# Final residual sum moved into PSUM accumulation, with the last layer norm's statistics and scaling reading the PSUM banks directly

A Trainium2 kernel in raw Bass, reviewed for correctness before it was run.

## The reference

~~~python
import numpy as np
import jax
import jax.numpy as jnp
def _softmax(x, axis=-1):
    return jax.nn.softmax(x, axis=axis)
def _gelu(x):
    return jax.nn.gelu(x, approximate=True)
def _silu(x):
    return jax.nn.silu(x)
def _sigmoid(x):
    return jax.nn.sigmoid(x)
def _layernorm(x, axis=-1, eps=1e-05):
    m = jnp.mean(x, axis=axis, keepdims=True)
    v = jnp.var(x, axis=axis, keepdims=True)
    return (x - m) / jnp.sqrt(v + eps)
def _scatter_add(tgt, idx, src, axis=0):
    return tgt.at[idx].add(src)
def _segment_sum(src, seg, n):
    return jax.ops.segment_sum(src, seg, n)
kernel_name = 'mk_seq_postln_d1_jaxref_r8_c46488'
def setup_inputs(seed: int=0):
    np.random.seed(seed)
    _w = jnp.asarray
    def _L0_attn_setup():
        import jax, jax.numpy as jnp
        import numpy as np
        B, L, D_MODEL, D_STATE, D_HIDDEN = (4, 512, 128, 32, 512)
        RMIN, RMAX, MAX_PHASE = (0.8, 0.95, 2.0 * np.pi)
        def _lru_scan(lam, Bu):
            lam_b = jnp.broadcast_to(lam, Bu.shape)
            def comb(a, b):
                return (a[0] * b[0], b[0] * a[1] + b[1])
            _, states = jax.lax.associative_scan(comb, (lam_b, Bu), axis=1)
            return states
        def _reference_tuple_inner(x3d, nu_log, theta_log, B_re, B_im, C_re, C_im, D_mat, W1, W2, res_logit):
            lam = jnp.exp(-jnp.exp(nu_log) + 1j * jnp.exp(theta_log))
            gamma = jnp.sqrt(1.0 - jnp.abs(lam) ** 2)
            Bn = gamma[:, None] * (B_re + 1j * B_im)
            Bu = jnp.einsum('bld,nd->bln', x3d.astype(jnp.complex64), Bn)
            states = _lru_scan(lam.astype(jnp.complex64), Bu)
            y = jnp.einsum('bln,mn->blm', states, C_re + 1j * C_im).real + jnp.einsum('bld,md->blm', x3d, D_mat)
            z = jax.nn.gelu(y @ W1) @ W2
            out = x3d + jax.nn.sigmoid(res_logit) * z
            st = states[:, -1]
            return (out, st)
        key = jax.random.key(seed)
        ks = jax.random.split(key, 10)
        u1 = jax.random.uniform(ks[0], (D_STATE,))
        u2 = jax.random.uniform(ks[1], (D_STATE,))
        nu_log = jnp.log(-0.5 * jnp.log(u1 * (RMAX ** 2 - RMIN ** 2) + RMIN ** 2))
        theta_log = jnp.log(MAX_PHASE * u2)
        B_re = jax.random.normal(ks[2], (D_STATE, D_MODEL)) / np.sqrt(2.0 * D_MODEL)
        B_im = jax.random.normal(ks[3], (D_STATE, D_MODEL)) / np.sqrt(2.0 * D_MODEL)
        C_re = jax.random.normal(ks[4], (D_MODEL, D_STATE)) / np.sqrt(D_STATE)
        C_im = jax.random.normal(ks[5], (D_MODEL, D_STATE)) / np.sqrt(D_STATE)
        D_mat = jax.random.normal(ks[6], (D_MODEL, D_MODEL)) / np.sqrt(D_MODEL)
        W1 = jax.random.normal(ks[7], (D_MODEL, D_HIDDEN)) * np.sqrt(2.0 / D_MODEL)
        W2 = jax.random.normal(ks[8], (D_HIDDEN, D_MODEL)) * np.sqrt(2.0 / D_HIDDEN)
        res_logit = jnp.asarray(-1.0, dtype=jnp.float32)
        x3d = jax.random.normal(ks[9], (B, L, D_MODEL), dtype=jnp.float32)
        return {'x3d': x3d, 'nu_log': nu_log, 'theta_log': theta_log, 'B_re': B_re, 'B_im': B_im, 'C_re': C_re, 'C_im': C_im, 'D_mat': D_mat, 'W1': W1, 'W2': W2, 'res_logit': res_logit}
    _L0_attn_in = _L0_attn_setup()
    def _L0_ffn_setup():
        import jax, jax.numpy as jnp
        import numpy as np
        TOP_K = 2
        key = jax.random.key(seed)
        ks = jax.random.split(key, 6)
        B, S, D, E, H = (4, 256, 128, 8, 512)
        x = jax.random.normal(ks[0], (B, S, D), dtype=jnp.float32)
        Wg = jax.random.normal(ks[1], (D, E), dtype=jnp.float32) * 0.02
        W1 = jax.random.normal(ks[2], (E, D, H), dtype=jnp.float32) * 0.02
        b1 = jnp.zeros((E, H), dtype=jnp.float32)
        W2 = jax.random.normal(ks[3], (E, H, D), dtype=jnp.float32) * 0.02
        b2 = jnp.zeros((E, D), dtype=jnp.float32)
        return {'x': x, 'Wg': Wg, 'W1': W1, 'b1': b1, 'W2': W2, 'b2': b2}
    _L0_ffn_in = _L0_ffn_setup()
    _d = {'L0_attn_x3d': _L0_attn_in['x3d'], 'L0_attn_nu_log': _L0_attn_in['nu_log'], 'L0_attn_theta_log': _L0_attn_in['theta_log'], 'L0_attn_B_re': _L0_attn_in['B_re'], 'L0_attn_B_im': _L0_attn_in['B_im'], 'L0_attn_C_re': _L0_attn_in['C_re'], 'L0_attn_C_im': _L0_attn_in['C_im'], 'L0_attn_D_mat': _L0_attn_in['D_mat'], 'L0_attn_W1': _L0_attn_in['W1'], 'L0_attn_W2': _L0_attn_in['W2'], 'L0_attn_res_logit': _L0_attn_in['res_logit'], 'L0_ffn_Wg': _L0_ffn_in['Wg'], 'L0_ffn_W1': _L0_ffn_in['W1'], 'L0_ffn_b1': _L0_ffn_in['b1'], 'L0_ffn_W2': _L0_ffn_in['W2'], 'L0_ffn_b2': _L0_ffn_in['b2']}
    _x0 = _d['L0_attn_x3d']
    _d['L0_attn_x3d'] = jax.random.normal(jax.random.fold_in(jax.random.key(seed), 1), (16, 256, 128), dtype=_x0.dtype)
    del _x0
    return _d
def reference(L0_attn_x3d, L0_attn_nu_log, L0_attn_theta_log, L0_attn_B_re, L0_attn_B_im, L0_attn_C_re, L0_attn_C_im, L0_attn_D_mat, L0_attn_W1, L0_attn_W2, L0_attn_res_logit, L0_ffn_Wg, L0_ffn_W1, L0_ffn_b1, L0_ffn_W2, L0_ffn_b2):
    def _L0_attn_ref(x3d, nu_log, theta_log, B_re, B_im, C_re, C_im, D_mat, W1, W2, res_logit):
        import jax, jax.numpy as jnp
        import numpy as np
        B, L, D_MODEL, D_STATE, D_HIDDEN = (4, 512, 128, 32, 512)
        RMIN, RMAX, MAX_PHASE = (0.8, 0.95, 2.0 * np.pi)
        def _lru_scan(lam, Bu):
            lam_b = jnp.broadcast_to(lam, Bu.shape)
            def comb(a, b):
                return (a[0] * b[0], b[0] * a[1] + b[1])
            _, states = jax.lax.associative_scan(comb, (lam_b, Bu), axis=1)
            return states
        def _reference_tuple_inner(x3d, nu_log, theta_log, B_re, B_im, C_re, C_im, D_mat, W1, W2, res_logit):
            lam = jnp.exp(-jnp.exp(nu_log) + 1j * jnp.exp(theta_log))
            gamma = jnp.sqrt(1.0 - jnp.abs(lam) ** 2)
            Bn = gamma[:, None] * (B_re + 1j * B_im)
            Bu = jnp.einsum('bld,nd->bln', x3d.astype(jnp.complex64), Bn)
            states = _lru_scan(lam.astype(jnp.complex64), Bu)
            y = jnp.einsum('bln,mn->blm', states, C_re + 1j * C_im).real + jnp.einsum('bld,md->blm', x3d, D_mat)
            z = jax.nn.gelu(y @ W1) @ W2
            out = x3d + jax.nn.sigmoid(res_logit) * z
            st = states[:, -1]
            return (out, st)
        return _reference_tuple_inner(x3d, nu_log, theta_log, B_re, B_im, C_re, C_im, D_mat, W1, W2, res_logit)[0]
    def _L0_ffn_ref(x, Wg, W1, b1, W2, b2):
        import jax, jax.numpy as jnp
        import numpy as np
        TOP_K = 2
        B, S, D = x.shape
        E = Wg.shape[1]
        xf = x.reshape(-1, D)
        T = xf.shape[0]
        logits = xf @ Wg
        probs = jax.nn.softmax(logits, axis=-1)
        weights, indices = jax.lax.top_k(probs, TOP_K)
        cw = jnp.zeros((T, E), dtype=x.dtype).at[jnp.arange(T)[:, None], indices].set(weights)
        out = jnp.zeros_like(xf)
        for e in range(E):
            h = jax.nn.gelu(xf @ W1[e] + b1[e], approximate=False)
            y = h @ W2[e] + b2[e]
            out = out + y * cw[:, e:e + 1]
        return out.reshape(B, S, D)
    x = L0_attn_x3d
    x = _layernorm(x + _L0_attn_ref(x, L0_attn_nu_log, L0_attn_theta_log, L0_attn_B_re, L0_attn_B_im, L0_attn_C_re, L0_attn_C_im, L0_attn_D_mat, L0_attn_W1, L0_attn_W2, L0_attn_res_logit), axis=-1)
    x = _layernorm(x + _L0_ffn_ref(x, L0_ffn_Wg, L0_ffn_W1, L0_ffn_b1, L0_ffn_W2, L0_ffn_b2), axis=-1)
    return x
_drawn_inputs = setup_inputs
def setup_inputs(seed=0):
    import zlib
    import numpy as np
    out = dict(_drawn_inputs(seed))
    spreads = {'L0_ffn_b1': (0.0, 0.8), 'L0_ffn_b2': (0.0, 0.36)}
    factors = {'L0_ffn_W1': 4.673, 'L0_ffn_W2': 4.239}
    for name, (base, spread) in spreads.items():
        noise = np.random.default_rng([zlib.crc32(name.encode()), seed]).standard_normal(out[name].shape)
        drawn = base * np.exp(spread * noise) if base else spread * noise
        out[name] = jnp.asarray(drawn.astype(out[name].dtype))
    for name, factor in factors.items():
        out[name] = (out[name] * factor).astype(out[name].dtype)
    return out
~~~

## The kernel before

This version passed the check below.

Parts that the change does not touch are left out, as marked.

~~~python
from contextlib import ExitStack
import concourse.bass as bass
from concourse import mybir
P = 128
F32 = mybir.dt.float32
F32R = mybir.dt.float32r
U32 = mybir.dt.uint32
I32 = mybir.dt.int32
ALU = mybir.AluOpType
ACT = mybir.ActivationFunctionType
AX_X = mybir.AxisListType.X
D = 128
NS = 32
H = 512
HB = H // P
E = 8
CHUNK = 512
QT = CHUNK // P
ROW = D + 2
EPS = 1e-5
ROUND = 1.5 * 2.0**23
ROUND15 = 1.5 * 2.0**8
TWO_PI = 6.283185
BIG = 3.0e38
PARTS = (3, 5)
SQ = 3
SLOTS = SQ * P
ROUTE1 = 1
PIECES = (0, 6, 10, 13, 16)
PADS = 6
FB = 4
YO = 21
def wait(eng, sem, value):
    if isinstance(value, int) and value <= 0:
        return
    eng.wait_ge(sem, value)
def build(nc, x, nu_log, theta_log, B_re, B_im, C_re, C_im, D_mat, W1, W2, res_logit,
          Wg, FW1, fb1, FW2, fb2, out):
    NSEQ, S, _ = x.shape
    T = NSEQ * S
    NCH = T // CHUNK
    NT = T // P
# ... lines 43 to 47 left out
    MT = sum(slots)
    MMAX = max(slots)
    NTP = max(tiles)
# ... lines 51 to 54 left out
    with ctx:
        def sb(name, shape, dt=F32):
            return ctx.enter_context(nc.sbuf_tensor(name, shape, dt))
        def sem(name):
            return ctx.enter_context(nc.semaphore(name))
        slots_d = nc.dram_tensor("slots_d", [MT * SLOTS, ROW], F32, kind="Internal").ap()
        results_d = nc.dram_tensor("results_d", [2 * T + MT * SLOTS, D], F32, kind="Internal").ap()
        bank = [ctx.enter_context(nc.psum_tensor(f"bank{i}", [P, 512], F32)) for i in range(8)]
        XT_PS, BU_PS, Y_PS, Z_PS, R_PS, LG_PS = bank[0], bank[1], bank[2], bank[5], bank[6], bank[7]
        H_PS = [bank[3], bank[4]]
        XTB_PS, ZB_PS, YB_PS = bank[0], [bank[1], bank[2]], [bank[5], bank[6]]
        ident = sb("ident", [P, P])
        ones = sb("ones", [P, P])
        before = sb("before", [P, P])
# ... lines 69 to 85 left out
        turn = sb("turn", [P, 4])
        late = sb("late", [P, 4 * CHUNK])
        early = sb("early", [P, max(4 * P + 2 * NS + S, 2 * NTP * (2 * E + 1) + MMAX * E)])
        steps = early[:, 4 * P + 2 * NS:4 * P + 2 * NS + S]
        ph, ph2 = (late[:, n * CHUNK:(n + 1) * CHUNK].rearrange("p (a s) -> p a s", a=2) for n in range(2))
        cs = sb("cs", [P, 2, S])
        tin = sb("tin", [P, S])
# ... lines 93 to 103 left out
        wgc = sb("wgc", [P, E])
        fst = late[:, 2 * CHUNK:4 * CHUNK].rearrange("p (a h) -> p a h", a=2)
        fw = sb("fw", [P, E, 4 * H], F32R)
        fbias = sb("fbias", [P, E, HB + 1])
        buse = sb("buse", [P, 2, HB + 1])
        work = sb("work", [P, max(YO * SLOTS, 11 * CHUNK)])
        pt, ut, qc, qs = (work[:, n * CHUNK:(n + 1) * CHUNK] for n in range(4))
        xr = work[:, 4 * CHUNK:6 * CHUNK].rearrange("p (k q d) -> p k q d", k=2, q=QT)
        xt32 = work[:, 6 * CHUNK:9 * CHUNK].rearrange("p (k n) -> p k n", k=3)
        aw_st = work[:, 9 * CHUNK:11 * CHUNK].rearrange("p (a h) -> p a h", a=2)
        yo = work[:, 0:YO * SLOTS].rearrange("p (m q d) -> p m q d", m=YO, q=SQ)
        xt_h, xt_l = sb("xt_h", [P, 2, CHUNK], F32R), sb("xt_l", [P, 2, CHUNK], F32R)
        y_h, y_l = sb("y_h", [P, CHUNK], F32R), sb("y_l", [P, CHUNK], F32R)
        h32 = sb("h32", [P, 2, CHUNK])
        h_h, h_l = sb("h_h", [P, HB, CHUNK], F32R), sb("h_l", [P, HB, CHUNK], F32R)
        rt = sb("rt", [P, CHUNK])
        st6 = sb("st6", [P, QT, 6])
        mv = sb("mv", [P, QT, 2])
# ... lines 122 to 127 left out
        lg = sb("lg", [P, NT, E])
        m12 = sb("m12", [P, 2, NTP])
        s12 = sb("s12", [P, 2, NTP])
        n = NTP * E
        oh = late[:, 0:2 * n].rearrange("p (k t e) -> p k t e", k=2, e=E)
        lg2, dst = (late[:, i * n:(i + 1) * n].rearrange("p (t e) -> p t e", e=E) for i in (2, 3))
        hits, incl = (late[:, i * n:(i + 1) * n] for i in (4, 5))
        eq, sc = (early[:, i * n:(i + 1) * n].rearrange("p (t e) -> p t e", e=E) for i in range(2))
        dk = sb("dk", [P, 2, NTP])
        slot_i = sb("slot_i", [P, 2, NT], U32)
        xin, xex = (early[:, 2 * n + i * NTP * (E + 1):2 * n + (i + 1) * NTP * (E + 1)] for i in range(2))
        den = sb("den", [P, NTP])
        rden = sb("rden", [P, NTP])
        cnt = sb("cnt", [P, 8, E])
        at = 2 * n + 2 * NTP * (E + 1)
        cmp = early[:, at:at + MMAX * E].rearrange("p (m e) -> p m e", e=E)
        ej = sb("ej", [P, MMAX])
        expert = sb("expert", [P, MT + 2])
        pair = sb("pair", [P, MT])
        experts = sb("experts", [P, MT], I32)
        ht_h = [h_h[:, b, 0:SLOTS] for b in range(HB)]
        ht_l = [h_l[:, b, 0:SLOTS] for b in range(HB)]
        xb = late[:, 4 * CHUNK - 2 * SQ * ROW:].rearrange("p (k q r) -> p k q r", k=2, q=SQ)
        xbt_h = [xt_h[:, k, 0:SLOTS] for k in range(2)]
        xbt_l = [xt_l[:, k, 0:SLOTS] for k in range(2)]
        yt = rt
        wslot = sb("wslot", [P, MT * SQ])
        dest = sb("dest", [P, MT * SQ], U32)
        sent = rows[:, 1].rearrange("p t r -> p (t r)")
        def y01(c):
            place, at = (sent, c) if c < PARTS[0] else (work, c - PARTS[0])
            return place[:, 2 * at * CHUNK:2 * (at + 1) * CHUNK].rearrange("p (a n) -> p a n", a=2)
        r3 = late[:, 0:FB * CHUNK].rearrange("p (k q d) -> p k q d", k=FB, q=QT)
        res = fw[:, :, :].rearrange("p e h -> p (e h)")[:, 0:NCH * CHUNK].bitcast(F32).rearrange("p (c q d) -> p c q d", c=NCH, q=QT)
        FQ = FB * QT
        f_st6 = early[:, 0:6 * FQ].rearrange("p (k q n) -> p k q n", k=FB, q=QT)
        f_mv = early[:, 6 * FQ:8 * FQ].rearrange("p (k q n) -> p k q n", k=FB, q=QT)
        f_var, f_nmean, f_rstd, f_nmr = (early[:, n * FQ:(n + 1) * FQ].rearrange("p (k q) -> p k q", k=FB) for n in range(8, 12))
        SUM_PS = [bank[i] for i in (1, 2, 0, 3, 4, 7)]
        names = """zero_ready const_ready par_loaded b_loaded aw_loaded
            exps_ready negnu_ready decay_ready om_ready gam_ready dve_link pool_link ones_ready sig_exp cs_ready
            tables_ready cc_ready setup_t setup_sb w_ready wgm_ready wgc_ready fw_hi fw_lo
            xT_ready xt_sb x_lo bu_ready p_ready u_ready q_ready y_ready y_hi y_lo
            pre_a h_act hh_ready hl_ready z_ready r_ready st_ready mv_ready ve_ready rstd_ready nmr_ready
            rt_ready row0_ready row1_ready lg_ready lg_sb
            hits_ready rank_ready rank_sb xin_ready xex_ready routed route_ready
            dispatched0 dispatched1 prefilled bias_loaded biasT_ready fbias_ready
            xTb_ready meta_ready w1use_ready w2use_ready xb_hi xb_lo preb_ready gelu_b hbh_ready hbh1_ready hbl_ready
            zb_ready yt_ready yT_ready yo_ready
            f_sum f_r f_st f_mv f_ve f_rstd f_nmr f_res f_res_last""".split()
        sm = {n: sem(n) for n in names}
        xr_loaded = [sem(f"xr_loaded{i}") for i in range(2)]
        fst_loaded = [sem(f"fst_loaded{i}") for i in range(2)]
        xb_loaded = [sem(f"xb_loaded{i}") for i in range(2)]
        kept = MT - YO
        GROUP = kept // 3
        assert kept % 3 == 0 and slots[0] <= kept
        returned = [sem(f"returned{i}") for i in range(4)]
        y0_loaded = [sem(f"y0_loaded{i}") for i in range(NCH)]
        y1_loaded = [sem(f"y1_loaded{i}") for i in range(NCH)]
        stored = sem("stored")
        NFW = 2 * E
        def pieces(c):
            return range(*PIECES[c:c + 2]) if c + 1 < len(PIECES) else range(0)
        def fw_src(n):
            return FW1[n] if n < E else FW2[n - E].rearrange("(c p) d -> p c d", p=P)
        def fw_stage(n):
            return fst[:, n % 2, :]
        def fw_stage_in(n):
            return fst[:, n % 2, :] if n < E else fst[:, n % 2, :].rearrange("p (c d) -> p c d", c=HB)
        def fw_dst(n, part):
            place = 2 * (n // E) + part
            return fw[:, n % E, place * H:(place + 1) * H]
        def wait_loaded(eng, g, k):
            eng.wait_ge(xb_loaded[k], 8 * (g - k) + 16)
        block = ctx.enter_context(nc.Block())
        @block.sync
        def _(sp):
            def over_states(src):
                return bass.AP(tensor=src.tensor, offset=0, ap=[[0, 4], [1, NS], [1, 1]])
            sp.dma_start(logs[:, 0:1], over_states(theta_log)).then_inc(sm["par_loaded"], 16)
            sp.dma_start(logs[:, 1:2], over_states(nu_log)).then_inc(sm["par_loaded"], 16)
# ... lines 210 to 264 left out
            def results(c):
                src = results_d[0:2 * T, :].rearrange("(a c q p) d -> c a p q d", a=2, q=QT, p=P)[c]
                for a in range(2):
                    sp.dma_start(y01(c)[:, a].rearrange("p (q d) -> p q d", q=QT), src[a]).then_inc((y0_loaded, y1_loaded)[a][c], 16)
            for i in range(3):
                sp.wait_ge(returned[i], 16 * SQ * GROUP)
# ... lines 271 to 275 left out
            for c in range(NCH):
                sp.wait_ge(sm["f_res"], c + 1)
                if c == NCH - 1:
                    sp.wait_ge(sm["f_res_last"], 1)
                sp.dma_start(out_t[c], res[:, c]).then_inc(stored, 16)
            sp.wait_ge(stored, 16 * NCH)
            sp.wait_ge(sm["prefilled"], 16 * PADS)
        @block.gpsimd
        def _(pool):
            pool.memset(ident[:], 0.0).then_inc(sm["pool_link"], 1)
            pool.memset(base_e[:], 2.718281828459045)
            pool.memset(minus[:], -1.0)
            pool.memset(halves[:], 0.5)
            pool.memset(mhalves[:], -0.5).then_inc(sm["pool_link"], 1)
            pool.iota(steps[:], [[1, S]], base=0, channel_multiplier=0, allow_small_or_imprecise_dtypes=True).then_inc(sm["const_ready"], 1)
            pool.wait_ge(sm["par_loaded"], 16 * 3)
            pool.wait_ge(sm["pool_link"], 2)
# ... lines 293 to 296 left out
            pool.tensor_tensor(decay[:], base_e[:, 0:1], negnu[:], ALU.pow).then_inc(sm["decay_ready"], 1)
            pool.affine_select(out=ident[:], in_=ident[:], compare_op=ALU.not_equal, fill=1.0, base=0,
                               pattern=[[-1, P]], channel_multiplier=1).then_inc(sm["const_ready"], 1)
            pool.wait_ge(sm["om_ready"], 1)
# ... lines 301 to 311 left out
            pool.affine_select(out=before[:], in_=ones[:], compare_op=ALU.is_gt, fill=0.0, base=0,
                               pattern=[[1, P]], channel_multiplier=-1).then_inc(sm["const_ready"], 1)
            pool.iota(rev[:], [[-1, E]], base=E, channel_multiplier=0, allow_small_or_imprecise_dtypes=True)
            pool.iota(tok[:], [[P, NT]], base=0, channel_multiplier=1, allow_small_or_imprecise_dtypes=True)
            pool.iota(dump[:], [[P, MT * SQ]], base=2 * T, channel_multiplier=1, allow_small_or_imprecise_dtypes=True)
            pool.iota(jio[:], [[1, MMAX]], base=0, channel_multiplier=0, allow_small_or_imprecise_dtypes=True)
            pool.memset(restart[:, :].rearrange("p (e t) -> p e t", e=E)[:, :, 0:1], 0.0).then_inc(sm["const_ready"], 1)
            def weights(n):
# ... lines 320 to 343 left out
            for c in range(NCH + 2):
                if c > routed:
                    if c == routed + 1:
                        pool.wait_ge(sm["prefilled"], 16 * PADS)
                        pool.wait_ge(sm["routed"], 1)
                        pool.wait_ge(sm["row1_ready"], PARTS[0])
                    last = min(4 * (c - routed) - 2, tiles[0])
                    for i in range(first, last):
                        dispatch(0, i)
                    first = last
                if c >= 2:
                    norm(c - 2)
# ... lines 356 to 363 left out
            def final_norm(c, k):
                pool.wait_ge(sm["f_mv"], QT * c + QT)
                wait(pool, sm["f_res"], c + 1 - FB)
                pool.tensor_tensor(f_var[:, k], f_mv[:, k, :, 1], epss[:, 4:8], ALU.add).then_inc(sm["f_ve"], 1)
                pool.tensor_tensor(f_nmean[:, k], f_mv[:, k, :, 0], minus[:], ALU.mult)
                pool.wait_ge(sm["f_ve"], c + 1)
                pool.tensor_tensor(f_rstd[:, k], f_var[:, k], mhalves[:], ALU.pow).then_inc(sm["f_rstd"], 1)
                pool.wait_ge(sm["f_rstd"], c + 1)
                pool.tensor_tensor(f_nmr[:, k], f_nmean[:, k], f_rstd[:, k], ALU.mult).then_inc(sm["f_nmr"], 1)
            for c in range(NCH):
                final_norm(c, c % FB)
        @block.scalar
        def _(act):
# ... lines 377 to 382 left out
            def rows_of(c):
                act.wait_ge(sm["nmr_ready"], c + 1)
                for q in range(QT):
                    i = QT * c + q
                    last = act.activation(rows[:, 0, i, 0:D], R_PS[:, q * D:(q + 1) * D], ACT.Identity, bias=nmr[:, q:q + 1], scale=rstd[:, i:i + 1])
                last.then_inc(sm["row0_ready"], 1)
                act.wait_ge(sm["row0_ready"], c + 1)
                act.copy(rows[:, 1, QT * c:QT * (c + 1), 0:D], rows[:, 0, QT * c:QT * (c + 1), 0:D]).then_inc(sm["row1_ready"], 1)
# ... lines 391 to 421 left out
            for a, b, src, sign in ((0, 0, cre, 1.0), (0, 1, cim, -1.0), (1, 0, cim, -1.0), (1, 1, cre, -1.0)):
                places = cc[:, a, :].rearrange("p (r b n) -> p r b n", r=2, b=2)[:, :, b, :]
                act.activation(places, src[:, :].rearrange("p (a n) -> p a n", a=1).to_broadcast([P, 2, NS]),
                               ACT.Copy, scale=sign).then_inc(sm["cc_ready"], 1)
            x_copy(0)
            act.wait_ge(sm["tables_ready"], 1)
            act.activation(cs[:, :, :].rearrange("p a s -> p (a s)"), ph[:, :, :].rearrange("p a s -> p (a s)"),
                           ACT.Sin, scale=TWO_PI).then_inc(sm["cs_ready"], 1)
            x_copy(1)
            act.preload_act_table_set("gelu_apprx_tanh_and_others")
# ... lines 432 to 435 left out
            def evacuate(g, k):
                act.wait_ge(sm["zb_ready"], HB * (g + 1))
                wait(act, sm["yT_ready"], g)
                act.activation(yt[:, 0:SLOTS], ZB_PS[k][:, 0:SLOTS], ACT.Identity,
                               bias=buse[:, k, HB:HB + 1]).then_inc(sm["yt_ready"], 1)
            def step(g, k, now, prev, nxt, far, nth):
                if prev and not now:
                    evacuate(g - 1, 1 - k)
                if now:
                    act.wait_ge(sm["w2use_ready"], g + 1)
                    for b in range(HB):
                        act.wait_ge(sm["preb_ready"], HB * g + (b + 1))
                        wait(act, sm["hbl_ready"], HB * g + (b - 1))
                        act.activation(h32[:, b % 2, 0:SLOTS], H_PS[b % 2][:, 0:SLOTS], ACT.Gelu,
                                       bias=buse[:, k, b:b + 1]).then_inc(sm["gelu_b"], 1)
                        if b % 2 == 0:
                            act.wait_ge(sm["gelu_b"], HB * g + (b + 1))
                            wait(act, sm["zb_ready"], HB * g + (b + 1 - HB))
                            act.copy(ht_h[b], h32[:, b % 2, 0:SLOTS]).then_inc(sm["hbh_ready"], 1)
                        if b == 1 and prev:
                            evacuate(g - 1, 1 - k)
                        if b == 1 and nxt:
                            x_high(g + 1, 1 - k)
                if prev:
                    act.wait_ge(sm["yT_ready"], g)
                    act.wait_ge(sm["meta_ready"], g)
                    for q in range(SQ):
                        i = (g - 1) * SQ + q
                        w = wslot[:, i:i + 1] if isinstance(i, int) else wslot[:, bass.ds(i, 1)]
                        last = act.activation(row_of_yo(g - 1, q), YB_PS[1 - k][:, q * D:(q + 1) * D], ACT.Copy, scale=w)
                    last.then_inc(sm["yo_ready"], 1)
            def row_of_yo(g, q):
                if isinstance(g, int):
                    return yo[:, g % YO, q, :]
                return yo[:, bass.ds(g % YO, 1), q, :].rearrange("p a d -> p (a d)")
            def second_exp():
                softmax_exp(1)
                act.preload_act_table_set("gelu_and_others")
            x_high(0, 0)
            rows_of(NCH - 2)
            def sent_back(i):
                return lambda: act.wait_ge(returned[i], 16 * SQ * GROUP)
            walk(act, MT, step, {ROUTE1: lambda: act.wait_ge(sm["rt_ready"], NCH),
                                 ROUTE1 + 1: lambda: rows_of(NCH - 1), ROUTE1 + 3: second_exp,
                                 **{YO + 1 + GROUP * i: sent_back(i) for i in range(3)}})
            def final_apply(c, k):
                act.wait_ge(sm["f_nmr"], c + 1)
                for q in range(QT if c < NCH - 1 else QT // 2):
                    last = act.activation(res[:, c, q, :], r3[:, k, q, :], ACT.Identity, bias=f_nmr[:, k, q:q + 1], scale=f_rstd[:, k, q:q + 1])
                last.then_inc(sm["f_res"], 1)
            for c in range(NCH):
                final_apply(c, c % FB)
        @block.vector
        def _(dve):
            chain = [0]
            def link(ins):
                chain[0] += 1
                ins.then_inc(sm["dve_link"], 1)
                dve.wait_ge(sm["dve_link"], chain[0])
            dve.wait_ge(sm["exps_ready"], 1)
            link(dve.tensor_scalar(turn[:, 0:1], exps[:, 0:1], 0.15915494309189535, None, ALU.mult))
            link(dve.tensor_scalar(turn[:, 1:2], turn[:, 0:1], ROUND, -ROUND, ALU.add, ALU.add))
            link(dve.tensor_tensor(turn[:, 0:1], turn[:, 0:1], turn[:, 1:2], ALU.subtract))
            link(dve.tensor_scalar(turn[:, 2:3], turn[:, 0:1], ROUND15, -ROUND15, ALU.add, ALU.add))
            link(dve.tensor_tensor(turn[:, 3:4], turn[:, 0:1], turn[:, 2:3], ALU.subtract))
            dve.wait_ge(sm["decay_ready"], 1)
            link(dve.tensor_tensor(om[:], decay[:], decay[:], ALU.mult))
            dve.tensor_scalar(om[:], om[:], -1.0, 1.0, ALU.mult, ALU.add).then_inc(sm["om_ready"], 1)
            dve.wait_ge(sm["const_ready"], 1)
            link(dve.tensor_scalar(ph[:, 0, :], steps[:], turn[:, 2:3], None, ALU.mult))
            link(dve.tensor_scalar(ph2[:, 0, :], ph[:, 0, :], ROUND, -ROUND, ALU.add, ALU.add))
            link(dve.tensor_tensor(ph[:, 1, :], ph[:, 0, :], ph2[:, 0, :], ALU.subtract))
            link(dve.scalar_tensor_tensor(out=ph2[:, 1, :], in0=steps[:], scalar=turn[:, 3:4], in1=ph[:, 1, :], op0=ALU.mult, op1=ALU.add))
            link(dve.tensor_scalar(ph2[:, 0, :], ph2[:, 1, :], 0.25, None, ALU.add))
            link(dve.tensor_scalar(cs[:, :, :], ph2[:, :, :], ROUND, -ROUND, ALU.add, ALU.add))
            dve.tensor_tensor(ph[:, :, :], ph2[:, :, :], cs[:, :, :], ALU.subtract).then_inc(sm["tables_ready"], 1)
            link(dve.tensor_scalar(rdec[:, :, :], ph2[:, :, :], 0.0, decay[:, 0:1], ALU.mult, ALU.add))
            link(dve.memset(rdec[:, :, 0:1], 0.0))
            dve.wait_ge(sm["setup_t"], 1)
            dve.tensor_copy(bt_h[:], Z_PS[:, 0:P])
            dve.tensor_copy(dt_h[:], Z_PS[:, P:2 * P])
# ... lines 517 to 528 left out
            def both(t):
                return t.rearrange("p (a s) -> p a s", a=1).to_broadcast([P, 2, S])
            def two(t):
                return t.rearrange("p (a s) -> p a s", a=2)
            def turn_in(c):
                dve.wait_ge(sm["bu_ready"], c + 1)
# ... lines 535 to 544 left out
            def stats(c):
                dve.wait_ge(sm["rt_ready"], c + 1)
                for q in range(QT):
                    dve.bn_stats(st6[:, q, :], R_PS[:, q * D:(q + 1) * D]).then_inc(sm["st_ready"], 1)
            def aggregate(c):
                dve.wait_ge(sm["st_ready"], QT * (c + 1))
# ... lines 551 to 596 left out
            def over_e(t, n):
                return t.rearrange("p (n a) -> p n a", a=1).to_broadcast([P, n, E])
            def route_choice(p, k):
                n, t0 = tiles[p], tile0[p]
# ... lines 601 to 640 left out
            def route_slots(p):
# ... lines 642 to 650 left out
                for k in range(2):
                    ins = dve.scalar_tensor_tensor(out=s12[:, k, 0:n], in0=dk[:, k, 0:n], scalar=-1.0, in1=tok[:, t0:t0 + n], op0=ALU.mult, op1=ALU.add)
                link(ins)
                for k in range(2):
                    dve.tensor_scalar(rows[:, k, t0:t0 + n, D], s12[:, k, 0:n], float(k * T - 2 * T - off), None, ALU.add)
# ... lines 656 to 690 left out
            def experts_of(g):
                at = experts[0:1, g:g + 1] if isinstance(g, int) else experts[0:1, bass.ds(g, 1)]
                e = dve.value_load(at, min_val=0, max_val=E * E * E - 1)
                return [e // (E * E), (e // E) % E, e % E]
            def part_of_weights(k, e, a):
                return dve.tensor_copy(wuse[k][:, 2 * a:2 * a + 2, :].rearrange("p a h -> p (a h)"),
                                       fw[:, bass.ds(e, 1), 2 * a * H:2 * (a + 1) * H].rearrange("p a h -> p (a h)"))
            def weights1(g, k, e):
# ... lines 699 to 730 left out
                            x_low(g + 1, 1 - k)
                            weights2(g + 1, 1 - k, e[0])
                            meta(g + 1, 1 - k)
                        if b == 3 and far:
                            weights1(g + 2, k, e[1])
            for c in range(NCH):
                chunk(c)
                if c == NCH - 2:
                    dve.wait_ge(sm["fw_lo"], NFW)
                    dve.wait_ge(sm["route_ready"], 1)
                    e = experts_of(0)
                    weights1(0, 0, e[0])
                    weights2(0, 0, e[0])
            logits(NCH - 1)
            route_choice(1, 0)
            x_low(0, 0)
            weights1(1, 1, e[1])
            meta(0, 0)
            route_choice(1, 1)
            def last_stats():
                stats(NCH - 1)
                aggregate(NCH - 1)
                route_hits(1)
            def second_ranks():
                route_exponents(1)
                route_ranks(1)
            def second_weights():
                route_weights(1)
                route_experts(1)
                dve.wait_ge(sm["route_ready"], 2)
            walk(dve, MT, step, {ROUTE1: last_stats, ROUTE1 + 1: second_ranks,
                                 ROUTE1 + 2: lambda: route_slots(1), ROUTE1 + 3: second_weights})
            def final_sum(c, k):
                wait(dve, sm["f_res"], c + 1 - FB)
                dve.wait_ge(sm["f_sum"], c + 1)
                dve.wait_ge(y1_loaded[c], 16)
                dve.tensor_tensor(r3[:, k].rearrange("p q d -> p (q d)"), SUM_PS[c % len(SUM_PS)][:], y01(c)[:, 1], ALU.add).then_inc(sm["f_r"], 1)
            def final_stats(c, k):
                dve.wait_ge(sm["f_r"], c + 1)
                for q in range(QT):
                    dve.bn_stats(f_st6[:, k, q, :], r3[:, k, q, :]).then_inc(sm["f_st"], 1)
            def final_aggregate(c, k):
                wait(dve, sm["f_nmr"], c + 1 - FB)
                dve.wait_ge(sm["f_st"], QT * c + QT)
                for q in range(QT):
                    dve.bn_aggr(f_mv[:, k, q, :], f_st6[:, k, q, :]).then_inc(sm["f_mv"], 1)
            late_from = PARTS[0] + 1
            for c in range(NCH):
                final_sum(c, c % FB)
                if c > late_from:
                    final_aggregate(c - 1, (c - 1) % FB)
                final_stats(c, c % FB)
                if c < late_from or c == NCH - 1:
                    final_aggregate(c, c % FB)
            c, k = NCH - 1, (NCH - 1) % FB
            dve.wait_ge(sm["f_nmr"], NCH)
            for q in range(QT // 2, QT):
                ins = dve.tensor_scalar(res[:, c, q, :], r3[:, k, q, :], f_rstd[:, k, q:q + 1], f_nmr[:, k, q:q + 1], ALU.mult, ALU.add)
            ins.then_inc(sm["f_res_last"], 1)
        @block.tensor
        def _(pe):
            mm = pe.matmul
            pe.wait_ge(sm["const_ready"], 2)
            def x_transposed(c):
                pe.wait_ge(xr_loaded[c % 2], 16 * (c // 2 + 1))
                wait(pe, sm["xt_sb"], c)
                for q in range(QT):
                    last = pe.transpose(XT_PS[:, q * P:(q + 1) * P], xr[:, c % 2, q, :], ident[:])
                last.then_inc(sm["xT_ready"], 1)
            x_transposed(0)
            pe.wait_ge(sm["b_loaded"], 16 * 7)
            pe.wait_ge(sm["cc_ready"], 4)
            pe.transpose(Z_PS[:, 0:P], ball[:], ident[:])
            pe.transpose(Z_PS[:, P:2 * P], dm[:], ident[:])
            pe.transpose(Z_PS[:, 2 * P:3 * P], cc[:, 0, :], ident[:])
            pe.transpose(Z_PS[:, 3 * P:4 * P], cc[:, 1, :], ident[:]).then_inc(sm["setup_t"], 1)
            def products(out_, wh, wl, xh, xl, start, stop):
                mm(out_, wh, xh, start=start, stop=False)
                mm(out_, wh, xl, start=False, stop=False)
                return mm(out_, wl, xh, start=False, stop=stop)
            def inputs(c):
                pe.wait_ge(sm["x_lo"], c + 1)
                wait(pe, sm["p_ready"], c)
                products(BU_PS[:], bt_h[:], bt_l[:], xt_h[:, c % 2, :], xt_l[:, c % 2, :], True, True).then_inc(sm["bu_ready"], 1)
            def logits(c):
                pe.wait_ge(sm["r_ready"], c + 1)
                wait(pe, sm["lg_sb"], c)
                if c == PARTS[0] + 1:
                    pe.wait_ge(sm["rank_sb"], 1)
                for q in range(QT):
                    last = mm(LG_PS[:, q * E:(q + 1) * E], rt[:, q * P:(q + 1) * P], wgc[:], start=True, stop=True)
                last.then_inc(sm["lg_ready"], 1)
            def r_transposed(c):
                wait(pe, sm["row0_ready"], c)
                for q in range(QT):
                    last = pe.transpose(R_PS[:, q * D:(q + 1) * D], rt[:, q * P:(q + 1) * P], ident[:])
                last.then_inc(sm["rt_ready"], 1)
            def outputs(c):
                wait(pe, sm["y_lo"], c)
                pe.wait_ge(sm["q_ready"], 2 * c + 2)
                mm(Y_PS[:], wcs[:, 0, :], qc, start=True, stop=False)
                mm(Y_PS[:], wcs[:, 1, :], qs, start=False, stop=False)
                products(Y_PS[:], dt_h[:], dt_l[:], xt_h[:, c % 2, :], xt_l[:, c % 2, :], False, True).then_inc(sm["y_ready"], 1)
            def chunk(c):
                pe.wait_ge(sm["y_lo"], c + 1)
                for b in range(HB):
                    wait(pe, sm["h_act"], HB * c + b - 1)
                    products(H_PS[b % 2][:], w1_h[:, b * P:(b + 1) * P], w1_l[:, b * P:(b + 1) * P], y_h[:], y_l[:],
                             True, True).then_inc(sm["pre_a"], 1)
                    if b == 1:
                        if c + 2 < NCH:
# ... lines 842 to 858 left out
            def ranks(p):
                pe.wait_ge(sm["const_ready"], 4)
                pe.wait_ge(sm["hits_ready"], p + 1)
                mm(LG_PS[:, 0:E], before[:], cnt[:, 0, :], start=True, stop=True)
                mm(LG_PS[:, E:2 * E], ones[:], cnt[:, 0, :], start=True, stop=True).then_inc(sm["rank_ready"], 1)
            x_transposed(1)
            pe.wait_ge(sm["setup_sb"], 1)
            inputs(0)
            pe.wait_ge(sm["ones_ready"], 1)
            pe.wait_ge(sm["bias_loaded"], 48)
            mm(LG_PS[:, 0:E], ones[:], wg[:], start=True, stop=True).then_inc(sm["wgm_ready"], 1)
            for b in range(HB + 1):
                last = pe.transpose(H_PS[0][:, b * E:(b + 1) * E], bst[:, b * P:(b + 1) * P], ident[0:E, 0:E])
            last.then_inc(sm["biasT_ready"], 1)
            outputs(0)
            inputs(1)
# ... lines 875 to 877 left out
            def xt(g, k):
                wait_loaded(pe, g, k)
                wait(pe, sm["xb_lo"], g)
                for q in range(SQ):
                    last = pe.transpose(XTB_PS[:, q * P:(q + 1) * P], xb[:, k, q, 0:D], ident[:])
                last.then_inc(sm["xTb_ready"], 1)
            def hidden(g, k, b):
                wait(pe, sm["gelu_b"], HB * g + (b - 1))
                products(H_PS[b % 2][:, 0:SLOTS], wuse[k][:, 0, b * P:(b + 1) * P], wuse[k][:, 1, b * P:(b + 1) * P],
                         xbt_h[k], xbt_l[k], True, True).then_inc(sm["preb_ready"], 1)
            def step(g, k, now, prev, nxt, far, nth):
                if now:
                    hidden(g, k, 2)
                    hidden(g, k, 3)
                if prev:
                    pe.wait_ge(sm["yt_ready"], g)
                    wait(pe, sm["yo_ready"], g - 2)
                    for q in range(SQ):
                        last = pe.transpose(YB_PS[1 - k][:, q * D:(q + 1) * D], yt[:, q * P:(q + 1) * P], ident[:])
                    last.then_inc(sm["yT_ready"], 1)
                if now:
                    pe.wait_ge(sm["w2use_ready"], g + 1)
                    for b in range(HB):
                        if b == 2 and nxt:
                            pe.wait_ge(sm["w1use_ready"], g + 2)
                            pe.wait_ge(sm["xb_lo"], g + 2)
                            hidden(g + 1, 1 - k, 0)
                            hidden(g + 1, 1 - k, 1)
                        if b == 3 and far:
                            xt(g + 2, k)
                        pe.wait_ge(sm["hbl_ready"], HB * g + (b + 1))
                        products(ZB_PS[k][:, 0:SLOTS], wuse[k][:, 2, b * D:(b + 1) * D], wuse[k][:, 3, b * D:(b + 1) * D],
                                 ht_h[b], ht_l[b], b == 0, b == HB - 1).then_inc(sm["zb_ready"], 1)
            for c in range(NCH):
                chunk(c)
            logits(NCH - 1)
            xt(0, 0)
            pe.wait_ge(sm["w1use_ready"], 1)
            pe.wait_ge(sm["xb_lo"], 1)
            hidden(0, 0, 0)
            hidden(0, 0, 1)
            xt(1, 1)
            r_transposed(NCH - 1)
            def after_last_rows():
                pe.wait_ge(sm["row0_ready"], NCH)
                ranks(1)
            walk(pe, MT, step, {ROUTE1 + 1: after_last_rows})
            def x1_sum(c):
                wait(pe, sm["f_r"], c + 1 - len(SUM_PS))
                out_ = SUM_PS[c % len(SUM_PS)][:, :].rearrange("p (q d) -> p q d", q=QT)
                mm(out_, ident[:], rows[:, 0, QT * c:QT * (c + 1), 0:D], start=True, stop=False)
            x1_before = {0: [0], 1: [1], 2: [2], 3: [3, 4, 5], 4: [6, 7]}
            for c in range(NCH):
                for n in x1_before.get(c, []):
                    x1_sum(n)
                pe.wait_ge(y0_loaded[c], 16)
                mm(SUM_PS[c % len(SUM_PS)][:], ident[:], y01(c)[:, 0], start=False, stop=True).then_inc(sm["f_sum"], 1)
def walk(eng, M, step, cuts):
    def one(g):
        if g in cuts:
            cuts[g]()
        step(g, g % 2, g < M, g >= 1, g + 1 < M, g + 2 < M, None)
    first = ROUTE1 + 3
    at = sorted({first, *(g for g in cuts if g > first), M - 2})
    for g in range(first):
        one(g)
    for a, b in zip(at, at[1:]):
        if a in cuts:
            cuts[a]()
        if b - a >= 2:
            with eng.Fori(0, (b - a) // 2) as i:
                for k in range(2):
                    step(2 * i + (a + k), (a + k) % 2, True, True, True, True, k)
        if (b - a) % 2:
            step(b - 1, (b - 1) % 2, True, True, True, True, None)
    one(M - 2)
    one(M - 1)
    one(M)
_INS = ["L0_attn_x3d", "L0_attn_nu_log", "L0_attn_theta_log", "L0_attn_B_re", "L0_attn_B_im", "L0_attn_C_re",
        "L0_attn_C_im", "L0_attn_D_mat", "L0_attn_W1", "L0_attn_W2", "L0_attn_res_logit",
        "L0_ffn_Wg", "L0_ffn_W1", "L0_ffn_b1", "L0_ffn_W2", "L0_ffn_b2"]
_OUTS = [((16, 256, 128), "float32")]
def kernel(**inputs):
    import numpy as _np
    import concourse.bacc as _bacc
    from concourse import mybir as _mybir
    from concourse.bass_utils import run_bass_kernel_spmd as _run
    nc = _bacc.Bacc("TRN2", target_bir_lowering=False, num_devices=1)
    arrays, args = {}, []
    for name in _INS:
# ... lines 968 to 970 left out
        args.append(nc.dram_tensor(f"in_{name}_dram", a.shape, _mybir.dt.from_np(a.dtype), kind="ExternalInput").ap())
    for i, (shape, dtype) in enumerate(_OUTS):
        dt = _mybir.dt.from_np(_np.dtype(dtype))
        args.append(nc.dram_tensor(f"out_{i}_dram", shape, dt, kind="ExternalOutput").ap())
    build(nc, *args)
    r = _run(nc, [arrays], core_ids=[0])
    return r.results[0]["out_0_dram"]
~~~

## The change

The closing stage adds the first-layer rows and the two expert results of each token, then normalises. The third addend now joins the tensor engine's accumulation group, so the vector engine no longer adds it or writes the `r3` staging tile. `bn_stats`, the scalar engine's scaling and the vector engine's share of the last chunk read the finished sum through `sum_of(c, q)`. Bank reuse is guarded by `f_res`, and `f_r` disappears.

~~~diff
--- before.py
+++ after.py
@@ -156,15 +156,16 @@
         sent = rows[:, 1].rearrange("p t r -> p (t r)")
         def y01(c):
             place, at = (sent, c) if c < PARTS[0] else (work, c - PARTS[0])
             return place[:, 2 * at * CHUNK:2 * (at + 1) * CHUNK].rearrange("p (a n) -> p a n", a=2)
-        r3 = late[:, 0:FB * CHUNK].rearrange("p (k q d) -> p k q d", k=FB, q=QT)
         res = fw[:, :, :].rearrange("p e h -> p (e h)")[:, 0:NCH * CHUNK].bitcast(F32).rearrange("p (c q d) -> p c q d", c=NCH, q=QT)
         FQ = FB * QT
         f_st6 = early[:, 0:6 * FQ].rearrange("p (k q n) -> p k q n", k=FB, q=QT)
         f_mv = early[:, 6 * FQ:8 * FQ].rearrange("p (k q n) -> p k q n", k=FB, q=QT)
         f_var, f_nmean, f_rstd, f_nmr = (early[:, n * FQ:(n + 1) * FQ].rearrange("p (k q) -> p k q", k=FB) for n in range(8, 12))
         SUM_PS = [bank[i] for i in (1, 2, 0, 3, 4, 7)]
+        def sum_of(c, q):
+            return SUM_PS[c % len(SUM_PS)][:, q * D:(q + 1) * D]
         names = """zero_ready const_ready par_loaded b_loaded aw_loaded
             exps_ready negnu_ready decay_ready om_ready gam_ready dve_link pool_link ones_ready sig_exp cs_ready
             tables_ready cc_ready setup_t setup_sb w_ready wgm_ready wgc_ready fw_hi fw_lo
             xT_ready xt_sb x_lo bu_ready p_ready u_ready q_ready y_ready y_hi y_lo
@@ -173,9 +174,9 @@
             hits_ready rank_ready rank_sb xin_ready xex_ready routed route_ready
             dispatched0 dispatched1 prefilled bias_loaded biasT_ready fbias_ready
             xTb_ready meta_ready w1use_ready w2use_ready xb_hi xb_lo preb_ready gelu_b hbh_ready hbh1_ready hbl_ready
             zb_ready yt_ready yT_ready yo_ready
-            f_sum f_r f_st f_mv f_ve f_rstd f_nmr f_res f_res_last""".split()
+            f_sum f_st f_mv f_ve f_rstd f_nmr f_res f_res_last""".split()
         sm = {n: sem(n) for n in names}
         xr_loaded = [sem(f"xr_loaded{i}") for i in range(2)]
         fst_loaded = [sem(f"fst_loaded{i}") for i in range(2)]
         xb_loaded = [sem(f"xb_loaded{i}") for i in range(2)]
@@ -480,9 +481,9 @@
                                  **{YO + 1 + GROUP * i: sent_back(i) for i in range(3)}})
             def final_apply(c, k):
                 act.wait_ge(sm["f_nmr"], c + 1)
                 for q in range(QT if c < NCH - 1 else QT // 2):
-                    last = act.activation(res[:, c, q, :], r3[:, k, q, :], ACT.Identity, bias=f_nmr[:, k, q:q + 1], scale=f_rstd[:, k, q:q + 1])
+                    last = act.activation(res[:, c, q, :], sum_of(c, q), ACT.Identity, bias=f_nmr[:, k, q:q + 1], scale=f_rstd[:, k, q:q + 1])
                 last.then_inc(sm["f_res"], 1)
             for c in range(NCH):
                 final_apply(c, c % FB)
         @block.vector
@@ -759,34 +760,29 @@
                 route_experts(1)
                 dve.wait_ge(sm["route_ready"], 2)
             walk(dve, MT, step, {ROUTE1: last_stats, ROUTE1 + 1: second_ranks,
                                  ROUTE1 + 2: lambda: route_slots(1), ROUTE1 + 3: second_weights})
-            def final_sum(c, k):
-                wait(dve, sm["f_res"], c + 1 - FB)
+            def final_stats(c, k):
+                wait(dve, sm["f_nmr"], c + 1 - FB)
                 dve.wait_ge(sm["f_sum"], c + 1)
-                dve.wait_ge(y1_loaded[c], 16)
-                dve.tensor_tensor(r3[:, k].rearrange("p q d -> p (q d)"), SUM_PS[c % len(SUM_PS)][:], y01(c)[:, 1], ALU.add).then_inc(sm["f_r"], 1)
-            def final_stats(c, k):
-                dve.wait_ge(sm["f_r"], c + 1)
                 for q in range(QT):
-                    dve.bn_stats(f_st6[:, k, q, :], r3[:, k, q, :]).then_inc(sm["f_st"], 1)
+                    dve.bn_stats(f_st6[:, k, q, :], sum_of(c, q)).then_inc(sm["f_st"], 1)
             def final_aggregate(c, k):
                 wait(dve, sm["f_nmr"], c + 1 - FB)
                 dve.wait_ge(sm["f_st"], QT * c + QT)
                 for q in range(QT):
                     dve.bn_aggr(f_mv[:, k, q, :], f_st6[:, k, q, :]).then_inc(sm["f_mv"], 1)
             late_from = PARTS[0] + 1
             for c in range(NCH):
-                final_sum(c, c % FB)
+                final_stats(c, c % FB)
                 if c > late_from:
                     final_aggregate(c - 1, (c - 1) % FB)
-                final_stats(c, c % FB)
                 if c < late_from or c == NCH - 1:
                     final_aggregate(c, c % FB)
             c, k = NCH - 1, (NCH - 1) % FB
             dve.wait_ge(sm["f_nmr"], NCH)
             for q in range(QT // 2, QT):
-                ins = dve.tensor_scalar(res[:, c, q, :], r3[:, k, q, :], f_rstd[:, k, q:q + 1], f_nmr[:, k, q:q + 1], ALU.mult, ALU.add)
+                ins = dve.tensor_scalar(res[:, c, q, :], sum_of(c, q), f_rstd[:, k, q:q + 1], f_nmr[:, k, q:q + 1], ALU.mult, ALU.add)
             ins.then_inc(sm["f_res_last"], 1)
         @block.tensor
         def _(pe):
             mm = pe.matmul
@@ -922,17 +918,19 @@
                 pe.wait_ge(sm["row0_ready"], NCH)
                 ranks(1)
             walk(pe, MT, step, {ROUTE1 + 1: after_last_rows})
             def x1_sum(c):
-                wait(pe, sm["f_r"], c + 1 - len(SUM_PS))
+                wait(pe, sm["f_res"], c + 1 - len(SUM_PS))
                 out_ = SUM_PS[c % len(SUM_PS)][:, :].rearrange("p (q d) -> p q d", q=QT)
                 mm(out_, ident[:], rows[:, 0, QT * c:QT * (c + 1), 0:D], start=True, stop=False)
             x1_before = {0: [0], 1: [1], 2: [2], 3: [3, 4, 5], 4: [6, 7]}
             for c in range(NCH):
                 for n in x1_before.get(c, []):
                     x1_sum(n)
                 pe.wait_ge(y0_loaded[c], 16)
-                mm(SUM_PS[c % len(SUM_PS)][:], ident[:], y01(c)[:, 0], start=False, stop=True).then_inc(sm["f_sum"], 1)
+                mm(SUM_PS[c % len(SUM_PS)][:], ident[:], y01(c)[:, 0], start=False, stop=False)
+                pe.wait_ge(y1_loaded[c], 16)
+                mm(SUM_PS[c % len(SUM_PS)][:], ident[:], y01(c)[:, 1], start=False, stop=True).then_inc(sm["f_sum"], 1)
 def walk(eng, M, step, cuts):
     def one(g):
         if g in cuts:
             cuts[g]()
~~~

## The check

The check is the build for the chip, then a run in the instruction-level simulator with its race detector on. The run must end, and the outputs must be finite and agree with the reference within bounds. The ways it can end:

A. it passes
B. a data race: two accesses to the same memory (SBUF, PSUM or DRAM) that nothing orders, a PSUM bank conflict among them
C. a semaphore race: a wait that different increments can meet, or an increment or clear that is not ordered with a wait and can change what the wait sees
D. deadlock or hang: instructions wait on each other for ever, whether the build finds the cycle, the simulator stops, or the run times out
E. NaN or inf turns up in an output or on the way
F. wrong values: finite, but they differ from the reference by more than the check allows
G. a read of memory that was never written or still holds another tile's data, or an access out of bounds
H. the build refuses the kernel: no space, an operand or instruction that the hardware rules do not allow, or a check of the builder such as low-precision accumulation
I. the chip stops the program with an error

## The review, before the run

NCH is 16·256/512 = 8, QT = 4, FB = 4, and `SUM_PS` has six banks. Chunks 6 and 7 therefore reuse the banks of chunks 0 and 1.

**Accumulation group.** `x1_sum` opens with `start=True`. The y0 product has `start=False, stop=False`, and the y1 product closes with `stop=True` and increments `f_sum`. There is one group per bank and each covers all 512 columns, so interleaving chunks 3, 4 and 5 clears no other group's bits. Values agree apart from rounding. The y1 product uses the same fp32 identity matmul as y0.

**y1 loads.** `pe.wait_ge(y1_loaded[c], 16)` precedes the new matmul. Each `y01(c)` region is loaded once and never rewritten. The vector engine inherits the ordering through `f_sum`.

**Bank reuse.** `wait(pe, sm["f_res"], c + 1 - len(SUM_PS))` gives `f_res >= 1` for chunk 6 and `>= 2` for chunk 7. `f_res` follows `f_nmr`, `f_mv` and `f_st`, so both the statistics reads and the scalar reads of the old chunk are over. Safe.

**Deadlock.** The tensor engine blocks before chunk 4 until chunks 0 and 1 have been applied. Those need only `f_sum` 1 and 2, already given, and the vector engine aggregates chunks 0 to 3 at once. At c = 4 `final_stats` needs `f_nmr >= 1`; at c = 7 it needs `>= 4`. All are reachable.

**Small tiles.** `f_st6[k]` is rewritten after `f_nmr >= c - 3`, which follows the aggregate that read it. `f_mv` keeps its wait. Pool's `f_res` wait still protects `f_var`, `f_rstd` and `f_nmr`.

**Semaphores.** `f_res` is incremented only by the scalar engine and `f_nmr` only by Pool. The counts match the waits.

**Operands.** `bn_stats` and `activation` from PSUM already occur on `R_PS`. The final `tensor_scalar` has one PSUM tensor input and two SBUF scalars, which is legal.

**Statistics against scaling.** For one chunk, `bn_stats` and `activation` share a bank, but the chain `f_st`, `f_mv`, `f_nmr` orders them. While the scalar engine applies chunk c, the vector engine's statistics for chunk c+1 are in another bank.

**Last chunk: the place that deserves least trust.** For c = 7, `final_apply` runs `range(QT // 2)`, so the scalar engine reads columns 0–255 of `SUM_PS[7 % 6]`, which is `bank[2]`. The vector engine does `dve.wait_ge(sm["f_nmr"], NCH)` and then reads `sum_of(c, q)` for q = 2 and 3, columns 256–511 of the same bank on the same 128 partitions.

Both engines are released by the same condition, `f_nmr >= 8`. Neither waits for the other: the vector engine does not wait for `f_res` 8, and the scalar engine does not wait for `f_res_last`. SP joins them, afterwards.

Before the change this split was harmless, because both halves came from `r3` in SBUF. In PSUM the bytes are disjoint but the bank is shared. The Trainium skill's "PSUM — Partial Sum Buffer" page says that two engines on one bank and quadrant at once collide, reads against reads included and disjoint columns included. It says the hardware reports an error rather than stalling.

The remaining doubt is whether the race detector counts two unordered reads of one PSUM bank. If it flags only pairs that include a write, nothing else here fails and the values are right. The visible code elsewhere orders scalar and vector reads of a shared bank: `R_PS` is read by `stats` and then by `rows_of` after `nmr_ready`. The earlier pass therefore does not show that the detector tolerates such a pair.

**Hidden lines.** A leftover use of `f_r` or `r3` would fail the build. That is unlikely, since the final stage is visible almost whole.

Chances: A 0.32, B 0.60, C 0.01, D 0.02, E 0.005, F 0.015, G 0.01, H 0.01, I 0.01.

Forecast: B.

## The result

The version failed with a data race.

~~~text
PsumBankConflict: PSUM bank conflict (core 0): Activation READ(bank2) and the earlier DVE READ(bank2) both use PSUM bank 2, partitions 0-31, and nothing orders them: the earlier instruction is DVE instruction #778 and engine Activation is only synchronized with DVE instructions through #776. Two engines may not access one 2048-byte PSUM bank within the same 32-partition quadrant at the same time, reads included and whether or not their bytes overlap (here partitions 0-127 on DVE and 0-127 on Activation): the bank is one single-ported RAM per partition and the hardware does not arbitrate. On trn2 the NEFF runs to completion and NRT reports TRAINIUM_NC_ERROR_TYPE_PSUM_COLLISION (NRT_EXEC_COMPLETED_WITH_ERR, code 1004), a colliding read can return corrupted data and a colliding Activation or DVE write is mostly dropped; measured for every pairing of a PE write, an Activation read or write and a DVE read or write in one block, clean across quadrants and across banks. Order the two with a semaphore wait, or put them on different banks. (neuron-cc's scheduler fences such pairs, in a pass concourse does not run; Tile serializes the accesses to each PSUM bank.)
Prior Instruction I-3362 : DVE TensorScalarPtr out=[dt.float32@fw_set+3968:[[16384, 128], [1, 128]]] in=[dt.float32@bank2_set+384:[[512, 128], [1, 128]], dt.float32@early_set+175:[[848, 128], [1, 1]], dt.float32@early_set+191:[[848, 128], [1, 1]]] op0=AluOpType.mult reverse0=False op1=AluOpType.add reverse1=False apply_transpose=False is_tensor_scalar_addr=False is_scalar_tensor_tensor=False is_tensor_tensor_scan=False negate_second_output=False  update:S[f_res_last]++1
Current Instruction I-2216 : ACT Activation wait:S[f_nmr]>=8 out=[dt.float32@fw_set+3584:[[16384, 128], [1, 128]]] in=[dt.float32@bank2_set:[[512, 128], [1, 128]], dt.float32@early_set+188:[[848, 128], [1, 1]], dt.float32@early_set+172:[[848, 128], [1, 1]], 0] func=ActivationFunctionType.Identity 
~~~

## The repair

A later version passed the same check. Against the failing version:

~~~diff
--- before.py
+++ after.py
@@ -169,19 +169,19 @@
             exps_ready negnu_ready decay_ready om_ready gam_ready dve_link pool_link ones_ready sig_exp cs_ready
             tables_ready cc_ready setup_t setup_sb w_ready wgm_ready wgc_ready fw_hi fw_lo
             xT_ready xt_sb x_lo bu_ready p_ready u_ready q_ready y_ready y_hi y_lo
             pre_a h_act hh_ready hl_ready z_ready r_ready st_ready mv_ready ve_ready rstd_ready nmr_ready
             rt_ready row0_ready row1_ready lg_ready lg_sb
             hits_ready rank_ready rank_sb xin_ready xex_ready routed route_ready
             dispatched0 dispatched1 prefilled bias_loaded biasT_ready fbias_ready
             xTb_ready meta_ready w1use_ready w2use_ready xb_hi xb_lo preb_ready gelu_b hbh_ready hbh1_ready hbl_ready
             zb_ready yt_ready yT_ready yo_ready
-            f_sum f_st f_mv f_ve f_rstd f_nmr f_res f_res_last""".split()
+            f_sum f_st f_mv f_ve f_rstd f_nmr f_res""".split()
         sm = {n: sem(n) for n in names}
         xr_loaded = [sem(f"xr_loaded{i}") for i in range(2)]
         fst_loaded = [sem(f"fst_loaded{i}") for i in range(2)]
         xb_loaded = [sem(f"xb_loaded{i}") for i in range(2)]
         kept = MT - YO
         GROUP = kept // 3
         assert kept % 3 == 0 and slots[0] <= kept
         returned = [sem(f"returned{i}") for i in range(4)]
         y0_loaded = [sem(f"y0_loaded{i}") for i in range(NCH)]
@@ -270,20 +270,18 @@
             for i in range(3):
                 sp.wait_ge(returned[i], 16 * SQ * GROUP)
             for c in range(PARTS[0]):
                 results(c)
             sp.wait_ge(returned[3], 16 * SQ * YO)
             for c in range(PARTS[0], NCH):
                 results(c)
             for c in range(NCH):
                 sp.wait_ge(sm["f_res"], c + 1)
-                if c == NCH - 1:
-                    sp.wait_ge(sm["f_res_last"], 1)
                 sp.dma_start(out_t[c], res[:, c]).then_inc(stored, 16)
             sp.wait_ge(stored, 16 * NCH)
             sp.wait_ge(sm["prefilled"], 16 * PADS)
         @block.gpsimd
         def _(pool):
             pool.memset(ident[:], 0.0).then_inc(sm["pool_link"], 1)
             pool.memset(base_e[:], 2.718281828459045)
             pool.memset(minus[:], -1.0)
             pool.memset(halves[:], 0.5)
@@ -475,19 +473,19 @@
             x_high(0, 0)
             rows_of(NCH - 2)
             def sent_back(i):
                 return lambda: act.wait_ge(returned[i], 16 * SQ * GROUP)
             walk(act, MT, step, {ROUTE1: lambda: act.wait_ge(sm["rt_ready"], NCH),
                                  ROUTE1 + 1: lambda: rows_of(NCH - 1), ROUTE1 + 3: second_exp,
                                  **{YO + 1 + GROUP * i: sent_back(i) for i in range(3)}})
             def final_apply(c, k):
                 act.wait_ge(sm["f_nmr"], c + 1)
-                for q in range(QT if c < NCH - 1 else QT // 2):
+                for q in range(QT):
                     last = act.activation(res[:, c, q, :], sum_of(c, q), ACT.Identity, bias=f_nmr[:, k, q:q + 1], scale=f_rstd[:, k, q:q + 1])
                 last.then_inc(sm["f_res"], 1)
             for c in range(NCH):
                 final_apply(c, c % FB)
         @block.vector
         def _(dve):
             chain = [0]
             def link(ins):
                 chain[0] += 1
@@ -772,23 +770,18 @@
                 for q in range(QT):
                     dve.bn_aggr(f_mv[:, k, q, :], f_st6[:, k, q, :]).then_inc(sm["f_mv"], 1)
             late_from = PARTS[0] + 1
             for c in range(NCH):
                 final_stats(c, c % FB)
                 if c > late_from:
                     final_aggregate(c - 1, (c - 1) % FB)
                 if c < late_from or c == NCH - 1:
                     final_aggregate(c, c % FB)
-            c, k = NCH - 1, (NCH - 1) % FB
-            dve.wait_ge(sm["f_nmr"], NCH)
-            for q in range(QT // 2, QT):
-                ins = dve.tensor_scalar(res[:, c, q, :], sum_of(c, q), f_rstd[:, k, q:q + 1], f_nmr[:, k, q:q + 1], ALU.mult, ALU.add)
-            ins.then_inc(sm["f_res_last"], 1)
         @block.tensor
         def _(pe):
             mm = pe.matmul
             pe.wait_ge(sm["const_ready"], 2)
             def x_transposed(c):
                 pe.wait_ge(xr_loaded[c % 2], 16 * (c // 2 + 1))
                 wait(pe, sm["xt_sb"], c)
                 for q in range(QT):
                     last = pe.transpose(XT_PS[:, q * P:(q + 1) * P], xr[:, c % 2, q, :], ident[:])
~~~

## Which parts matter

Each of these was run through the same check:

- only the part of the repair at lines 279 to 280 (from `if c == NCH - 1:`) of the failing version: failed with a data race, as before
- only the part of the repair at lines 484 to 484 (from `for q in range(QT if c < NCH - 1 else QT // 2):`) of the failing version: failed with a data race, as before
- only the part of the repair at lines 781 to 785 (from `c, k = NCH - 1, (NCH - 1) % FB`) of the failing version: deadlocked ("DeadlockException: Deadlock detected! / simulate(): machine quiescent with 5 timeline(s) still parked — deadlock: /   core 0 I-231: parked on SemWait { wait: SyncWait { sync_type: semaphore, id: 185, ant_name: Some("f_res_last"), wait_mode: sem_ge_imm, wait_value: Some(1), wait_reg: None }, receive_overhead_ns: 0 }")
- the repair without its part at lines 178 to 178 (from `f_sum f_st f_mv f_ve f_rstd f_nmr f_res f_res_last""".split()`) of the failing version: passed the check
- the repair without its part at lines 484 to 484 (from `for q in range(QT if c < NCH - 1 else QT // 2):`) of the failing version: gave wrong values ("output 0 (16, 256, 128): relative error 2.500e-01 (under 2e-2 is asked for); farthest at (15, 85, 85): 7.312744855880737e-06 for 4.117366790771484")

## Why

**The fault.** After the change the finished sum stays in PSUM, and the last chunk is still divided between two engines. NCH is 8, so the last chunk is c = 7, and `SUM_PS[7 % 6]` is the second entry, `bank[2]`.

The scalar engine runs `for q in range(QT if c < NCH - 1 else QT // 2):` and reads columns 0 to 255 through `sum_of(c, q)`. The vector engine runs `for q in range(QT // 2, QT):` and reads columns 256 to 511 of the same bank, on the same 128 partitions.

The scalar engine starts after `act.wait_ge(sm["f_nmr"], c + 1)`, which is 8 here. The vector engine starts after `dve.wait_ge(sm["f_nmr"], NCH)`, also 8. One value releases both, and neither waits for the other. SP joins them only afterwards, through `f_res` and `f_res_last`.

**The message, counted out.** The scalar instruction writes `fw_set+3584`, which is 7 · 512, so it is chunk 7, q = 0. It reads `bank2_set` at offset 0 and waits for `S[f_nmr]>=8`. The vector instruction writes 3584 + 384 and reads `bank2_set+384`, so it is q = 3 of the same chunk.

The scalar engine is synchronised with the vector engine only through instruction #776, while the conflicting read is #778. That fits a chain `f_mv`, then Pool, then `f_nmr`, which ends at the last aggregate, with the two `tensor_scalar` instructions after it. The numbering itself is not shown.

Before the change both halves were read from `r3` in SBUF, where a shared PSUM bank could not matter.

**The repair.** Three of its parts work together:

- Removing the vector engine's tail takes away the second reader, and that removes the race. It is a real cure, because no unordered pair is left on that bank. With this part alone, SP comes first in the code with `sp.wait_ge(sm["f_res_last"], 1)`, and the vector tail that held the only visible increment stood later. With the tail gone nothing can satisfy SP, and the run deadlocked on exactly that wait.
- Removing SP's wait is therefore needed in this repair, which has no other increment of `f_res_last`, once the tail is gone. Alone it failed with the race as before.
- Widening `final_apply` to `range(QT)` writes the two quarters that the tail used to write. Alone it failed with the race as before, since the vector tail still read the bank. Without it, the rest of the repair gave wrong values at (15, 85, 85).

Token 85 of sequence 15 is token 341 of chunk 7 if tokens are stored in order, so q = 2. That is a quarter nobody writes in that run. Half of one chunk in eight is 1/16 of the output. If those places hold almost nothing and the error is measured as a norm, it comes to √(1/16) = 0.25, as reported. The measure is not shown.

Dropping `f_res_last` from the list of names is only tidying: the repair without that part passed.

The tensor engine's third addend, the `f_res` guard on bank reuse and the statistics read from PSUM are unchanged in the passing version, so they are not the fault.

**Not settled.** Keeping the split and placing `dve.wait_ge(sm["f_res"], NCH)` before the vector tail should also order the pair; not run. What the repair costs in time is not shown.

## On a chip

It could do harm on a chip: the Trainium skill's PSUM page reports, measured on trn2, that overlapping scalar and vector reads of one bank and quadrant raise `PSUM_COLLISION` (status 1004) and mostly return wrong data, disjoint columns included. Here one semaphore value releases both engines, so overlap is possible; the scalar engine may still be scaling chunk 6 when that value arrives, and this kernel's timing on a chip is not shown.

## The review in hindsight

The forecast and the cause were both right. The deciding step was to evaluate the bank index for the last chunk, "`SUM_PS[7 % 6]`, which is `bank[2]`", and then to see that "Both engines are released by the same condition, `f_nmr >= 8`". The tool named the same bank, the scalar engine's wait for `f_nmr` to reach 8, and one read inside each of the two column ranges: columns 0 to 127 and 384 to 511.

The review also kept apart two things that are easily merged. It showed that statistics and scaling of one chunk are ordered through `f_st`, `f_mv` and `f_nmr`, and that this chain does not cover the vector engine's own later reads.

The remaining 0.32 on passing rested on one doubt, "whether the race detector counts two unordered reads of one PSUM bank". The code could not settle that, and the review said why the earlier pass did not either. The result settles it: the detector counts reads against reads, whether or not the bytes overlap.

## What to carry to other kernels

When an intermediate moves from SBUF to PSUM, list again every pair of engines that reads it: a split by columns that was safe in SBUF can become an unordered access to one bank. Two reads by different engines count, and disjoint columns do not help; check that the two lie in different banks or different 32-partition quadrants, are ordered by a semaphore, or run on one engine, as in the repair. Two engines released by the same semaphore value are not ordered with each other by that wait. When the second reader is removed, its output range must be given to someone else, and every wait that it alone satisfied must go or be given its increment by another instruction: leaving out the first gave wrong values here, and leaving the wait in place with no increment deadlocked.
